# A change to a kernel

A Trainium2 kernel in Tile for eight cores. Each change is traced through the code before it is run; then its result is given, and at the end why.

## The inputs

From the reference program:

~~~python
kernel_name = 'mk_adj_preln_d2_adj_128_8f1b4a'
~~~

The reference program's inputs, by name, type and shape, before any split over the cores:

~~~text
x: bfloat16 [16, 1024, 128]
adj: bfloat16 [1024, 1024]
L0_gnn_weight: bfloat16 [128, 128]
L0_gnn_bias: bfloat16 [128]
L1_gnn_w3_w: bfloat16 [128, 256]
L1_gnn_w3_b: bfloat16 [128]
L1_gnn_u3_w: bfloat16 [128, 128]
L1_gnn_u3_b: bfloat16 [128]
L1_gnn_w4_w: bfloat16 [128, 256]
L1_gnn_w4_b: bfloat16 [128]
L1_gnn_w5_w: bfloat16 [128, 256]
L1_gnn_w5_b: bfloat16 [128]
L1_gnn_u5_w: bfloat16 [128, 128]
L1_gnn_u5_b: bfloat16 [128]
~~~

## The kernel

This version passes the check below.

~~~python
from contextlib import ExitStack
from concourse import bass, mybir
from concourse.libnrt import ArmIdentity
from concourse.masks import make_identity
from concourse.kernels.custom_comms.operand import get_peer_info
BF = mybir.dt.bfloat16
F16 = mybir.dt.float16
F32 = mybir.dt.float32
ENG = mybir.EngineType
ACT = mybir.ActivationFunctionType
ALU = mybir.AluOpType
EPS = 1e-5
N, D, NB, NT, NH = 1024, 128, 2, 8, 2
HN = N // NH
CH = 256
STEPS = 5
CORES = 8
ARMS = 128
def input_shard_spec():
    return {"x": (("core_a", "core_b", "hbm"), None, None)}
def kernel(tc, ins, outs):
    nc = tc.nc
    x, adj, out = ins["x"][:, :, :], ins["adj"][:, :], outs[0][:, :, :]
    pe, dve, act, pool, sp = nc.tensor, nc.vector, nc.scalar, nc.gpsimd, nc.sync
    with ExitStack() as es:
        cst = es.enter_context(tc.tile_pool(name="cst", bufs=1))
        wk = es.enter_context(tc.tile_pool(name="wk", bufs=3))
        ps = es.enter_context(tc.tile_pool(name="ps", bufs=1, space=bass.MemoryType.PSUM))
        ident = cst.tile([128, 128], BF, name="ident")
        identh = cst.tile([128, 128], F16, name="identh")
        make_identity(nc, identh[:])
        make_identity(nc, ident[:])
        eps = cst.tile([128, 1], F32, name="eps")
        nhalf = cst.tile([128, 2], F32, name="nhalf")
        warm = cst.tile([128, 1], F32, name="warm")
        dve.memset(eps[:], EPS)
        dve.memset(nhalf[:], -0.5)
        act.activation(out=warm[:], in_=eps[:], func=ACT.Sqrt)
        xs = [cst.tile([128, NT, D], BF, name=f"xs{b}") for b in range(NB)]
        adjT = [cst.tile([128, NT, HN], BF, name=f"adjT{hf}") for hf in range(NH)]
        x_v = x.rearrange("b (t p) d -> b p t d", p=128)
        w0 = cst.tile([128, D], BF, name="w0")
        w3 = cst.tile([128, 2 * D], BF, name="w3")
        w4 = cst.tile([128, 2 * D], BF, name="w4")
        w5 = cst.tile([128, 2 * D], BF, name="w5")
        u3 = cst.tile([128, D], BF, name="u3")
        u5 = cst.tile([128, D], BF, name="u5")
        b0 = cst.tile([128, D], BF, name="b0")
        bias = cst.tile([128, 5], BF, name="bias")
        sp.dma_start(out=xs[0][:, 0:4], in_=x_v[0, :, 0:4])
        sp.dma_start(out=xs[0][:, 4:8], in_=x_v[0, :, 4:8])
        sp.dma_start(out=xs[1][:], in_=x_v[1])
        sp.dma_start(out=b0[:], in_=ins["L0_gnn_bias"][:].rearrange("(a d) -> a d", a=1).broadcast_to([128, D]))
        sp.dma_start(out=w0[:], in_=ins["L0_gnn_weight"][:, :])
        for i in range(N // CH):
            sp.dma_start_transpose(out=adjT[i // 2][:, :, (i % 2) * CH:(i % 2 + 1) * CH], in_=adj[i * CH:(i + 1) * CH, :])
        for t, n in ((w4, "L1_gnn_w4_w"), (w5, "L1_gnn_w5_w"), (w3, "L1_gnn_w3_w"),
                     (u3, "L1_gnn_u3_w"), (u5, "L1_gnn_u5_w")):
            sp.dma_start(out=t[:], in_=ins[n][:, :])
        for i, n in enumerate(("w3_b", "w4_b", "w5_b", "u3_b", "u5_b")):
            sp.dma_start(out=bias[:, i:i + 1], in_=ins["L1_gnn_" + n][:].rearrange("(d a) -> d a", a=1))
        h0 = [cst.tile([128, NT, D], F16, name=f"h0{b}") for b in range(NB)]
        xb = cst.tile([128, NB, NT, D], F32, name="xb")
        x1 = cst.tile([128, NB, NT, D], F32, name="x1")
        hN = [[[cst.tile([128, 4, D], F16, name=f"hN{i}{b}{hf}") for hf in range(NH)] for b in range(NB)] for i in range(2)]
        hT = [[cst.tile([128, HN], F16, name=f"hT{b}{hf}") for hf in range(NH)] for b in range(NB)]
        class LN:
            def __init__(self, n, src, dst):
                self.n, self.src, self.dst = n, src, dst
                self.st = wk.tile([128, n, 6], F32, name=f"st{n}")
                self.mv = wk.tile([128, n, 2], F32, name=f"mv{n}")
                self.sd = wk.tile([128, n], F32, name=f"sd{n}")
                self.rs = wk.tile([128, n], F32, name=f"rs{n}")
                self.nm = wk.tile([128, n], F32, name=f"nm{n}")
            def bn(self, it):
                for i in it:
                    dve.bn_stats(out=self.st[:, i, :], in_=self.src(i))
            def aggr(self, it):
                for i in it:
                    dve.bn_aggr(out=self.mv[:, i, :], in_=self.st[:, i, :])
            def stats(self, it):
                self.bn(it)
                self.aggr(it)
            def sqrt(self):
                act.activation(out=self.sd[:], in_=self.mv[:, :, 1], func=ACT.Sqrt, bias=eps[:])
            def rstd_pool(self):
                pool.tensor_scalar_add(self.sd[:], self.mv[:, :, 1], EPS)
                pool.tensor_tensor(out=self.rs[:], in0=self.sd[:], in1=nhalf[:, :self.n], op=ALU.pow)
            def nmean(self):
                dve.scalar_tensor_tensor(out=self.nm[:], in0=self.mv[:, :, 0], scalar=-1.0, in1=self.rs[:],
                                         op0=ALU.mult, op1=ALU.mult)
            def rstd(self):
                dve.reciprocal(self.rs[:], self.sd[:])
            def coef(self):
                self.rstd()
                self.nmean()
            def norm_act(self, it):
                for i in it:
                    act.activation(out=self.dst(i), in_=self.src(i), func=ACT.Relu, bias=self.nm[:, i:i + 1],
                                   scale=self.rs[:, i:i + 1])
            def norm_ts(self, eng, it):
                for i in it:
                    if eng is pool:
                        pool.tensor_scalar(self.dst(i), self.src(i), self.rs[:, i:i + 1], self.nm[:, i:i + 1], op0=ALU.mult, op1=ALU.add)
                    else:
                        dve.tensor_scalar(self.dst(i), self.src(i), self.mv[:, i, 0:1], self.rs[:, i:i + 1], op0=ALU.subtract, op1=ALU.mult)
        mg, mt, ln2 = {}, {}, {}
        def mm(b, i, ks=range(NT), order=range(NT)):
            if (b, i) not in mg:
                mg[b, i] = ps.tile([128, 2, CH], F32, name=f"mg{b}{i}", tag=(("M0", "M1", "G0", "G1"), ("C0", "C1", "T0", "T1"))[b][i])
            for k in ks:
                pe.matmul(mg[b, i][:, 0], lhsT=h0[b][:, k], rhs=adjT[i // 2][:, k, (i % 2) * CH:(i % 2 + 1) * CH],
                          start=(k == order[0]), stop=(k == order[-1]))
        def mcopy(b, i):
            mt[b, i] = wk.tile([128, CH], BF, name="mT0")
            act.copy(mt[b, i][:], mg[b, i][:, 0])
        def w0_mm(b, i):
            for j in range(2):
                js = slice(j * 128, (j + 1) * 128)
                pe.matmul(mg[b, i][:, 1, js], lhsT=mt[b, i][:, js], rhs=w0[:], start=True, stop=True)
        def relu(b, i):
            h = hN[0][b][i // 2][:, 2 * (i % 2):2 * (i % 2) + 2]
            dve.tensor_scalar_max(h, h, 0.0)
        def x1_add(b, i):
            dve.tensor_add(x1[:, b, 2 * i:2 * i + 2], mg[b, i][:, 1].rearrange("p (t d) -> p t d", d=D), xb[:, b, 2 * i:2 * i + 2])
            ln2[b, i] = LN(2, lambda j: x1[:, b, 2 * i + j], lambda j: hN[0][b][i // 2][:, 2 * (i % 2) + j])
            ln2[b, i].stats(range(2))
        def xb_add(b, hf):
            pool.tensor_add(xb[:, b, hf * 4:hf * 4 + 4], xs[b][:, hf * 4:hf * 4 + 4],
                            b0[:].rearrange("p (a d) -> p a d", a=1).broadcast_to([128, 4, D]))
        w3s = cst.tile([128, D], F32, name="w3s")
        w4s = cst.tile([128, D], F32, name="w4s")
        wb = cst.tile([128, 3, D], F16, name="wb")
        bzp = cst.tile([128, 3], F32, name="bzp")
        bz = cst.tile([128, 3], F32, name="bz")
        wh = cst.tile([128, 3, 128], F16, name="wh")
        ub = cst.tile([128, 2, 128], BF, name="ub")
        def weights_pool():
            pool.tensor_add(w4s[:], w4[:, 0:D], w4[:, D:2 * D])
            pool.tensor_copy(wb[:, 0], w4s[:])
            pool.tensor_add(wb[:, 2], w5[:, 0:D], w5[:, D:2 * D])
            pool.tensor_add(w3s[:], w3[:, 0:D], w3[:, D:2 * D])
            pool.tensor_sub(wb[:, 1], w3s[:], w4s[:])
            pool.tensor_add(bzp[:, 1:2], bias[:, 1:2], bias[:, 3:4])
            pool.tensor_add(bzp[:, 0:1], bias[:, 0:1], bias[:, 3:4])
            pool.tensor_add(bzp[:, 2:3], bias[:, 2:3], bias[:, 4:5])
        def u_t():
            pb = ps.tile([128, 2, 128], BF, name="wpb", tag="M0")
            for j, u in enumerate((u3, u5)):
                pe.transpose(pb[:, j], u[:], ident[:])
            act.copy(ub[:], pb[:])
        ph = {}
        def w_t_mm():
            ph[0] = ps.tile([128, 3, 128], F16, name="wph", tag="G0")
            for j in range(3):
                pe.transpose(ph[0][:, j], wb[:, j], identh[:])
        def w_t_copy():
            act.copy(wh[:], ph[0][:])
        def h_t(b, hf):
            sp.dma_start_transpose(out=hT[b][hf][:].rearrange("p (a b) -> p a b", b=128),
                                   in_=hN[0][b][hf][:].rearrange("p a b -> p (a b)"))
        wT = {"w4": wh[:, 0], "wd": wh[:, 1], "w5": wh[:, 2], "u3": ub[:, 0], "u5": ub[:, 1]}
        class Unit:
            def __init__(self, s, b, hf):
                self.s, self.b, self.hf, self.h, self.done = s, b, hf, hT[b][hf][:], set()
                tags = "MGM" if s == 0 and b == 0 else "CGC" if s == 0 else "MGC"
                self.tag = {n: f"{g}{hf}" for n, g in zip("MGC", tags)}
            def psum(self, n):
                return ps.tile([128, HN], F32, name=n, tag=self.tag[n])[:]
            def prod(self, ts):
                hn = hN[self.s % 2][self.b]
                for t in ts:
                    if t == 0:
                        self.M = self.psum("M")
                    pe.matmul(self.M, lhsT=hn[t // 4][:, t % 4, :], rhs=adjT[self.hf][:, t, :], start=(t == 0), stop=(t == NT - 1))
            def copy(self):
                self.mT = wk.tile([128, HN], BF, name="mT")
                if self.s == 0:
                    act.copy(self.mT[:], self.M)
                else:
                    dve.tensor_copy(self.mT[:], self.M)
            def gate(self):
                self.G = self.psum("G")
                pe.matmul(self.G, lhsT=wT["u3"], rhs=self.h, start=True, stop=False)
                pe.matmul(self.G, lhsT=wT["w4"], rhs=self.mT[:], start=False, stop=True)
            def reset(self):
                self.r = wk.tile([128, HN], F16, name="r")
                act.activation(out=self.r[:], in_=self.G, func=ACT.Sigmoid, bias=bz[:, 1:2])
            def rest(self):
                s, b, hf, h = self.s, self.b, self.hf, self.h
                rh, z, hv, df = (wk.tile([128, HN], F16, name=n) for n in ("rh", "z", "hv", "df"))
                dve.tensor_mul(rh[:], self.r[:], h)
                pe.matmul(self.G, lhsT=wT["wd"], rhs=self.mT[:], start=False, stop=True, skip_group_check=True)
                act.activation(out=z[:], in_=self.G, func=ACT.Sigmoid, bias=bz[:, 0:1])
                C = self.psum("C")
                pe.matmul(C, lhsT=wT["w5"], rhs=self.mT[:], start=True, stop=False)
                pe.matmul(C, lhsT=wT["u5"], rhs=rh[:], start=False, stop=True)
                act.activation(out=hv[:], in_=C, func=ACT.Tanh, bias=bz[:, 2:3])
                dve.tensor_sub(df[:], hv[:], h)
                dve.tensor_mul(df[:], df[:], z[:])
                dve.tensor_add(h, df[:], h)
                hnext = hN[(s + 1) % 2][b][hf][:]
                if s < STEPS - 2 or b == 0:
                    sp.dma_start_transpose(out=hnext, in_=h)
                else:
                    T = ps.tile([128, HN], F16, name="T", tag=f"T{hf}")
                    for j in range(4):
                        pe.transpose(T[:, j * 128:(j + 1) * 128], h[:, j * 128:(j + 1) * 128], identh[:])
                    dve.tensor_copy(hnext, T[:].rearrange("p (t d) -> p t d", d=D))
            def finish(self):
                for n, f in (("prod", lambda: self.prod(range(NT))), ("copy", self.copy), ("gate", self.gate),
                             ("reset", self.reset), ("rest", self.rest)):
                    if n not in self.done:
                        f()
        first = [Unit(0, 0, hf) for hf in range(NH)]
        first[0].done = {"prod"}
        first[1].done = {"prod", "copy", "gate", "reset"}
        with tc.manual_schedule(engines={ENG.PE, ENG.DVE, ENG.Activation, ENG.Pool}):
            wp = ps.tile([128, 128], F32, name="wp", tag="T1")
            for j in range(17):
                pe.matmul(wp[:], lhsT=ident[:], rhs=xs[1][:, 0], start=True, stop=True)
            A, B = 0, 1
            R4 = range(4)
            la = [LN(4, lambda i, o=o: xs[0][:, o + i], lambda i, o=o: h0[0][:, o + i]) for o in (0, 4)]
            lb = [LN(4, lambda i, o=o: xs[1][:, o + i], lambda i, o=o: h0[1][:, o + i]) for o in (0, 4)]
            la[0].stats(R4)
            la[0].sqrt()
            la[1].bn(R4)
            la[0].coef()
            la[1].aggr(R4)
            la[0].norm_act((0, ))
            la[0].norm_ts(pool, (2, 3))
            la[1].sqrt()
            la[0].norm_act((1, ))
            lb[0].bn((0, ))
            la[1].coef()
            la[1].norm_act((3, ))
            la[1].norm_ts(pool, (2, ))
            la[1].norm_ts(dve, (0, 1))
            dve.tensor_scalar_max(h0[0][:, 2:7], h0[0][:, 2:7], 0.0)
            xb_add(0, 0)
            lb[0].bn((1, 2, 3))
            lb[0].aggr(R4)
            mm(A, 0)
            lb[0].sqrt()
            lb[1].bn((0, 1))
            lb[0].coef()
            lb[0].norm_act((0, 1))
            lb[0].norm_ts(pool, (2, 3))
            lb[1].bn((2, 3))
            lb[1].aggr(R4)
            lb[1].sqrt()
            mcopy(A, 0)
            dve.tensor_scalar_max(h0[1][:, 2:4], h0[1][:, 2:4], 0.0)
            lb[1].coef()
            mm(A, 1)
            lb[1].norm_act((3, ))
            lb[1].norm_ts(dve, (0, 1, 2))
            mcopy(A, 1)
            xb_add(0, 1)
            xb_add(1, 0)
            dve.tensor_scalar_max(h0[1][:, 4:7], h0[1][:, 4:7], 0.0)
            ready = (0, 1, 2, 3, 7, 4, 5, 6)
            mm(B, 0, ready[:4], ready)
            w0_mm(A, 0)
            mm(B, 1, ready[:4], ready)
            mm(B, 0, ready[4:5], ready)
            w0_mm(A, 1)
            mm(B, 0, ready[5:], ready)
            x1_add(A, 0)
            mcopy(B, 0)
            ln2[A, 0].sqrt()
            xb_add(1, 1)
            mm(A, 2)
            x1_add(A, 1)
            mcopy(A, 2)
            ln2[A, 1].sqrt()
            mm(B, 1, ready[4:], ready)
            ln2[A, 0].coef()
            ln2[A, 0].norm_act(range(2))
            w0_mm(A, 2)
            w0_mm(B, 0)
            mm(A, 3)
            x1_add(A, 2)
            mcopy(A, 3)
            ln2[A, 1].coef()
            first[1].prod(range(0, 2))
            w0_mm(A, 3)
            ln2[A, 2].sqrt()
            ln2[A, 1].norm_act(range(2))
            x1_add(A, 3)
            h_t(A, 0)
            mcopy(B, 1)
            ln2[A, 2].coef()
            ln2[A, 3].sqrt()
            ln2[A, 2].norm_act(range(2))
            mm(B, 2)
            first[1].prod(range(2, 3))
            w0_mm(B, 1)
            ln2[A, 3].coef()
            mcopy(B, 2)
            ln2[A, 3].norm_act(range(2))
            h_t(A, 1)
            x1_add(B, 0)
            weights_pool()
            mm(B, 3)
            u_t()
            first[1].prod(range(3, 5))
            w0_mm(B, 2)
            w_t_mm()
            mcopy(B, 3)
            x1_add(B, 1)
            ln2[B, 0].sqrt()
            w_t_copy()
            ln2[B, 1].sqrt()
            ln2[B, 0].coef()
            ln2[B, 0].norm_act(range(2))
            first[1].prod(range(5, 8))
            first[0].prod(range(0, 1))
            w0_mm(B, 3)
            first[0].prod(range(1, 8))
            first[1].copy()
            x1_add(B, 2)
            ln2[B, 1].coef()
            ln2[B, 2].sqrt()
            act.activation(out=warm[:], in_=eps[:], func=ACT.Sigmoid)
            act.copy(bz[:], bzp[:])
            ln2[B, 1].norm_ts(pool, range(2))
            x1_add(B, 3)
            ln2[B, 3].rstd_pool()
            relu(B, 1)
            h_t(B, 0)
            first[1].gate()
            first[1].reset()
            ln2[B, 2].rstd()
            ln2[B, 2].norm_ts(dve, range(2))
            relu(B, 2)
            ln2[B, 3].norm_ts(dve, range(2))
            relu(B, 3)
            h_t(B, 1)
        x1d = [tc.dram_tile([N, D], F32, name=f"x1d{b}") for b in range(NB)]
        x1p = [cst.tile([128, N // CH, 2, D], F32, name=f"x1p{b}") for b in range(NB)]
        for b in range(NB):
            sp.dma_start(out=x1d[b][:, :].rearrange("(t p) d -> p t d", p=128), in_=x1[:, b])
            sp.dma_start(out=x1p[b][:], in_=x1d[b][:, :].rearrange("(c p t) d -> p c t d", p=128, t=2))
        for s in range(STEPS - 1):
            for b in range(NB):
                for hf in range(NH):
                    u = first[hf] if s == 0 and b == 0 else Unit(s, b, hf)
                    u.finish()
        s = STEPS - 1
        every = [cst.tile([128, CORES, CH], BF, name=f"every{i}") for i in range(NB * N // CH + 1)]
        for e in every:
            pool.tensor_copy(e[:, 1, 0:1], hN[s % 2][1][0][:, 0, 0:1])
        ops, pieces = {}, []
        bank = {}
        def psum(i, c):
            if (i, c) not in bank:
                n = "MGCT"[i]
                f16 = i == 3 and not chunks[c][0]
                bank[i, c] = ps.tile([128, CH], F16 if f16 else F32, name=f"{n}l{c}", tag=f"{n}{c % 2}")
            return bank[i, c]
        chunks = [(b, hf, lo, w) for b in range(NB) for hf in range(NH) for lo, w in
                  (((0, 256), (256, 128), (384, 128)) if b == hf == 1 else ((0, 256), (256, 256)))]
        def chunk(c, b, hf, lo, w):
            sl, fr = slice(lo, lo + w), slice(0, w)
            c0, k = lo // CH * CH, (hf * HN + lo) // CH
            pp = slice((lo - c0) // 2, (lo - c0 + w) // 2)
            h = hT[b][hf][:, sl]
            mT, r, rh, z, hv, df = (cst.tile([128, w], BF if n == "mT" else F16, name=f"{n}{c}")
                                    for n in ("mT", "r", "rh", "z", "hv", "df"))
            res = every[c][:, 0]
            pieces.append((b, k, pp, res))
            f = w / 256
            t_pe, t_act, t_dve = 0.131 * f, 0.143 + 0.215 * f, 0.068 + 0.134 * f
            def op(name, eng, dur, deps, emit):
                ops[c, name] = (eng, dur, [(c, d) if isinstance(d, str) else d for d in deps], emit)
            def mm(i, w_, rhs, **kw):
                pe.matmul(psum(i, c)[:, fr], lhsT=wT[w_], rhs=rhs, **kw)
            def prod(t):
                pe.matmul(psum(0, c)[:, fr], lhsT=hN[s % 2][b][t // 4][:, t % 4, :], rhs=adjT[hf][:, t, sl],
                          start=(t == 0), stop=(t == NT - 1))
            def tr(t):
                o = psum(3, c)[pp, t * 128:(t + 1) * 128]
                if b:
                    pe.matmul(o, lhsT=df[:, t::2], rhs=identh[:], start=True, stop=False)
                    pe.matmul(o, lhsT=hv[:, t::2], rhs=identh[:], start=False, stop=True)
                else:
                    pe.transpose(o, hv[:, t::2], identh[:])
            def old(name):
                return [(c - 2, name)] if c > 1 else []
            for t in range(NT):
                op(f"M{t}", "PE", t_pe, [f"M{t - 1}"] if t else old("cp"), lambda t=t: prod(t))
            op("cp", "ACT", 0.16 + 0.104 * f, ["M7"], lambda: act.copy(mT[:], psum(0, c)[:, fr]))
            op("u3", "PE", t_pe, old("z"), lambda: mm(1, "u3", h, start=True, stop=False))
            op("w4", "PE", t_pe, ["cp", "u3"], lambda: mm(1, "w4", mT[:], start=False, stop=True))
            op("r", "ACT", t_act, ["w4"], lambda: act.activation(out=r[:], in_=psum(1, c)[:, fr], func=ACT.Sigmoid, bias=bz[:, 1:2]))
            op("rh", "DVE", t_dve, ["r"], lambda: dve.tensor_mul(rh[:], r[:], h))
            op("wd", "PE", t_pe, ["r"], lambda: mm(1, "wd", mT[:], start=False, stop=True, skip_group_check=True))
            op("z", "ACT", t_act, ["wd"], lambda: act.activation(out=z[:], in_=psum(1, c)[:, fr], func=ACT.Sigmoid, bias=bz[:, 0:1]))
            op("w5", "PE", t_pe, ["cp"] + old("hv"), lambda: mm(2, "w5", mT[:], start=True, stop=False))
            op("u5", "PE", t_pe, ["w5", "rh"], lambda: mm(2, "u5", rh[:], start=False, stop=True))
            op("hv", "ACT", t_act, ["u5"], lambda: act.activation(out=hv[:], in_=psum(2, c)[:, fr], func=ACT.Tanh, bias=bz[:, 2:3]))
            if b:
                op("zh", "DVE", t_dve, ["z"], lambda: dve.tensor_mul(df[:], z[:], h))
                op("df", "DVE", t_dve, ["zh"], lambda: dve.tensor_sub(df[:], h, df[:]))
                op("h", "DVE", t_dve, ["hv", "z"], lambda: dve.tensor_mul(hv[:], z[:], hv[:]))
            else:
                op("df", "DVE", t_dve, ["hv"], lambda: dve.tensor_sub(df[:], hv[:], h))
                op("zv", "DVE", t_dve, ["df", "z"], lambda: dve.tensor_mul(df[:], df[:], z[:]))
                op("h", "DVE", t_dve, ["zv"], lambda: dve.tensor_add(hv[:], df[:], h))
            for t in range(2):
                op(f"T{t}", "PE", 0.131 if b else 0.066, ["h", "df"] + ([f"T{t - 1}"] if t else old("res")), lambda t=t: tr(t))
            op("res", "DVE", 0.335, ["T0", "T1"], lambda: dve.tensor_add(
                res[pp].rearrange("p (t d) -> p t d", d=D),
                psum(3, c)[pp].rearrange("p (t d) -> p t d", d=D), x1p[b][pp, k]))
        for c, x in enumerate(chunks):
            chunk(c, *x)
        def schedule():
            gap = {"PE": 0.19, "ACT": 0.17, "DVE": 0.14}
            def lag(d, o):
                e = ops[d][0]
                return gap[e] if e != ops[o][0] else 0.125 if e == "DVE" else 0.0
            users = {o: [u for u in ops if o in ops[u][2]] for o in ops}
            path, store = {}, 0.0
            stores = {}
            for c in reversed(range(len(chunks))):
                store += 1.46 * chunks[c][3] / 256
                stores[c] = store
            def tail(o):
                if o not in path:
                    path[o] = ops[o][1] + max([tail(u) + lag(o, u) for u in users[o]] +
                                              ([3.3 + stores[o[0]]] if o[1] == "res" else []))
                return path[o]
            free = {"PE": 0.0, "ACT": 0.0, "DVE": 0.0}
            start, end, left = {}, {}, list(ops)
            while left:
                best = None
                for o in left:
                    eng, dur, deps, _ = ops[o]
                    if any(d not in end for d in deps):
                        continue
                    key = (max([free[eng]] + [end[d] + lag(d, o) for d in deps]), -tail(o))
                    if best is None or key < best[0]:
                        best = (key, o)
                o = best[1]
                start[o], end[o] = best[0][0], best[0][0] + ops[o][1]
                free[ops[o][0]] = end[o]
                left.remove(o)
            return sorted(ops, key=lambda o: start[o])
        with tc.manual_schedule(engines={ENG.PE, ENG.DVE, ENG.Activation}):
            for o in schedule():
                ops[o][3]()
        pa_of = {}
        for k in range(ARMS):
            a = ArmIdentity(k, n=ARMS)
            pa_of[a.logical] = a.pa
        out_v = out.rearrange("(r b) (c p t) d -> b c p r (t d)", b=NB, p=128, t=2)
        with tc.collective(replica_groups=[list(range(CORES))], sems=len(pieces), shared_outs=[e[:, 1:] for e in every]) as cc:
            for arm in tc.SwitchCoreId([ENG.Pool, ENG.SP], n=ARMS):
                rank = arm.logical % CORES
                root = pa_of[arm.logical - rank]
                if rank == 0:
                    cc.wait_entry_barrier(synchronizes=[])
                for i, (b, c, ps_, res) in enumerate(pieces):
                    if rank:
                        peer = get_peer_info(arm.pa, root)
                        cc.remote_dma(every[i][ps_, rank, :], res[ps_], remote_sem=cc.sems[i], pid=peer.peer_pid,
                                      routing_id=peer.peer_routing_id, dma_engine_mask=peer.peer_dma_mask)
                    else:
                        total = sum(bin(get_peer_info(pa_of[arm.logical + k], root).peer_dma_mask).count("1")
                                    for k in range(1, CORES))
                        cc.wait_inc(cc.sems[i], total, acquire=[every[i][ps_, 1:]])
                        sp.dma_start(out=out_v[b, c, ps_], in_=every[i][ps_])
~~~

## The check

Each version is built for the chip and then run in the instruction-level simulator with its race detector on. The run must end, and the outputs must be finite and agree with the reference within bounds. A version can fail by a data race, a semaphore race, a deadlock, NaN or inf, wrong values, a read of memory that it has not written, or a refusal by the build. The simulator fills memory that was never written with NaN and refuses most reads of bytes that still belong to an earlier tile. Tile gives a tile its slot at its first write; tiles of one tag take their slots in the order in which the code first writes them, while other ready work may be reordered; a deadlock over slots is found when the kernel is built.

## Change 1, to the kernel above

~~~diff
--- before.py
+++ after.py
@@ -179,25 +179,37 @@
                     act.copy(self.mT[:], self.M)
                 else:
                     dve.tensor_copy(self.mT[:], self.M)
-            def gate(self):
+            def u3(self):
                 self.G = self.psum("G")
                 pe.matmul(self.G, lhsT=wT["u3"], rhs=self.h, start=True, stop=False)
+            def w4(self):
                 pe.matmul(self.G, lhsT=wT["w4"], rhs=self.mT[:], start=False, stop=True)
+            def tile(self, n):
+                return wk.tile([128, HN], F16, name=n)
             def reset(self):
-                self.r = wk.tile([128, HN], F16, name="r")
+                self.r = self.tile("r")
                 act.activation(out=self.r[:], in_=self.G, func=ACT.Sigmoid, bias=bz[:, 1:2])
-            def rest(self):
+            def rh(self):
+                self.rht = self.tile("rh")
+                dve.tensor_mul(self.rht[:], self.r[:], self.h)
+            def wd(self):
+                pe.matmul(self.G, lhsT=wT["wd"], rhs=self.mT[:], start=False, stop=True, skip_group_check=True)
+            def update(self):
+                self.z = self.tile("z")
+                act.activation(out=self.z[:], in_=self.G, func=ACT.Sigmoid, bias=bz[:, 0:1])
+            def w5(self):
+                self.C = self.psum("C")
+                pe.matmul(self.C, lhsT=wT["w5"], rhs=self.mT[:], start=True, stop=False)
+            def u5(self):
+                pe.matmul(self.C, lhsT=wT["u5"], rhs=self.rht[:], start=False, stop=True)
+            def cand(self):
+                self.hv = self.tile("hv")
+                act.activation(out=self.hv[:], in_=self.C, func=ACT.Tanh, bias=bz[:, 2:3])
+            def state(self):
                 s, b, hf, h = self.s, self.b, self.hf, self.h
-                rh, z, hv, df = (wk.tile([128, HN], F16, name=n) for n in ("rh", "z", "hv", "df"))
-                dve.tensor_mul(rh[:], self.r[:], h)
-                pe.matmul(self.G, lhsT=wT["wd"], rhs=self.mT[:], start=False, stop=True, skip_group_check=True)
-                act.activation(out=z[:], in_=self.G, func=ACT.Sigmoid, bias=bz[:, 0:1])
-                C = self.psum("C")
-                pe.matmul(C, lhsT=wT["w5"], rhs=self.mT[:], start=True, stop=False)
-                pe.matmul(C, lhsT=wT["u5"], rhs=rh[:], start=False, stop=True)
-                act.activation(out=hv[:], in_=C, func=ACT.Tanh, bias=bz[:, 2:3])
-                dve.tensor_sub(df[:], hv[:], h)
-                dve.tensor_mul(df[:], df[:], z[:])
+                df = self.tile("df")
+                dve.tensor_sub(df[:], self.hv[:], h)
+                dve.tensor_mul(df[:], df[:], self.z[:])
                 dve.tensor_add(h, df[:], h)
                 hnext = hN[(s + 1) % 2][b][hf][:]
                 if s < STEPS - 2 or b == 0:
@@ -207,14 +219,12 @@
                     for j in range(4):
                         pe.transpose(T[:, j * 128:(j + 1) * 128], h[:, j * 128:(j + 1) * 128], identh[:])
                     dve.tensor_copy(hnext, T[:].rearrange("p (t d) -> p t d", d=D))
-            def finish(self):
-                for n, f in (("prod", lambda: self.prod(range(NT))), ("copy", self.copy), ("gate", self.gate),
-                             ("reset", self.reset), ("rest", self.rest)):
-                    if n not in self.done:
-                        f()
-        first = [Unit(0, 0, hf) for hf in range(NH)]
-        first[0].done = {"prod"}
-        first[1].done = {"prod", "copy", "gate", "reset"}
+            def gates(self):
+                for f in (self.copy, self.u3, self.w4, self.reset, self.rh, self.wd, self.update, self.w5, self.u5, self.cand,
+                          self.state):
+                    f()
+        second = [Unit(0, 1, hf) for hf in range(NH)]
+        U0, U1 = (Unit(0, 0, hf) for hf in range(NH))
         with tc.manual_schedule(engines={ENG.PE, ENG.DVE, ENG.Activation, ENG.Pool}):
             wp = ps.tile([128, 128], F32, name="wp", tag="T1")
             for j in range(17):
@@ -284,7 +294,7 @@
             x1_add(A, 2)
             mcopy(A, 3)
             ln2[A, 1].coef()
-            first[1].prod(range(0, 2))
+            U1.prod(range(0, 2))
             w0_mm(A, 3)
             ln2[A, 2].sqrt()
             ln2[A, 1].norm_act(range(2))
@@ -295,7 +305,7 @@
             ln2[A, 3].sqrt()
             ln2[A, 2].norm_act(range(2))
             mm(B, 2)
-            first[1].prod(range(2, 3))
+            U1.prod(range(2, 3))
             w0_mm(B, 1)
             ln2[A, 3].coef()
             mcopy(B, 2)
@@ -305,7 +315,7 @@
             weights_pool()
             mm(B, 3)
             u_t()
-            first[1].prod(range(3, 5))
+            U1.prod(range(3, 5))
             w0_mm(B, 2)
             w_t_mm()
             mcopy(B, 3)
@@ -315,29 +325,53 @@
             ln2[B, 1].sqrt()
             ln2[B, 0].coef()
             ln2[B, 0].norm_act(range(2))
-            first[1].prod(range(5, 8))
-            first[0].prod(range(0, 1))
+            U1.prod(range(5, 8))
+            U0.prod(range(0, 1))
             w0_mm(B, 3)
-            first[0].prod(range(1, 8))
-            first[1].copy()
+            U0.prod(range(1, 8))
+            U1.copy()
             x1_add(B, 2)
             ln2[B, 1].coef()
             ln2[B, 2].sqrt()
             act.activation(out=warm[:], in_=eps[:], func=ACT.Sigmoid)
             act.copy(bz[:], bzp[:])
+            U0.copy()
             ln2[B, 1].norm_ts(pool, range(2))
             x1_add(B, 3)
             ln2[B, 3].rstd_pool()
             relu(B, 1)
             h_t(B, 0)
-            first[1].gate()
-            first[1].reset()
             ln2[B, 2].rstd()
             ln2[B, 2].norm_ts(dve, range(2))
             relu(B, 2)
             ln2[B, 3].norm_ts(dve, range(2))
             relu(B, 3)
             h_t(B, 1)
+            U1.u3()
+            U1.w4()
+            U1.reset()
+            U0.u3()
+            U1.w5()
+            second[0].prod(range(4))
+            U0.w4()
+            U0.reset()
+            second[0].prod(range(4, 5))
+            U1.wd()
+            U1.update()
+            second[0].prod(range(5, 6))
+            U1.rh()
+            U1.u5()
+            U1.cand()
+            U0.w5()
+            U0.wd()
+            U0.rh()
+            second[0].prod(range(6, 7))
+            U0.u5()
+            U0.cand()
+            U0.update()
+            second[0].prod(range(7, 8))
+            U1.state()
+            U0.state()
         x1d = [tc.dram_tile([N, D], F32, name=f"x1d{b}") for b in range(NB)]
         x1p = [cst.tile([128, N // CH, 2, D], F32, name=f"x1p{b}") for b in range(NB)]
         for b in range(NB):
@@ -346,8 +380,11 @@
         for s in range(STEPS - 1):
             for b in range(NB):
                 for hf in range(NH):
-                    u = first[hf] if s == 0 and b == 0 else Unit(s, b, hf)
-                    u.finish()
+                    if s or b:
+                        u = Unit(s, b, hf) if s else second[hf]
+                        if s or hf:
+                            u.prod(range(NT))
+                        u.gates()
         s = STEPS - 1
         every = [cst.tile([128, CORES, CH], BF, name=f"every{i}") for i in range(NB * N // CH + 1)]
         for e in every:
~~~

### Trace

**Step 1. Hunks in order, no judgement.**
- Hunk 1: `gate` becomes `u3` and `w4`. `rest` becomes `rh`, `wd`, `update`, `w5`, `u5`, `cand`, `state`. `tile(n)` wraps `wk.tile([128, HN], F16, name=n)`. Buffers are r, rh, z, hv, df and the G and C PSUM tiles.
- Hunk 2: `finish` and `first` go. `gates`, `second` (Units 0,1,hf) and `U0, U1` (Units 0,0,hf) appear.
- Hunks 3 to 5: `first[1].prod` is renamed `U1.prod`.
- Hunk 6: `U0.copy()` enters the manual block. `first[1].gate/reset` leave. A tail interleaves U0, U1 and `second[0].prod`, touching M0, M1, G0, G1, C0.
- Hunk 7: the loop skips s=0,b=0, skips `prod` for `second[0]`, and calls `gates`.

**Step 2. Names.** Do the methods shadow data?
- The methods `rh`, `u3`, `w4`, `w5`, `u5` are class attributes. The instance attributes are `M, G, C, mT, r, rht, z, hv, h, s, b, hf, tag, done`.
- The product is kept in `self.rht`, so the method `rh` survives its own call. `tag` and `tile` differ.
- `u_t` reads the closure `u3`, which class scope does not hide.
- No printed line still uses `first`, `rest` or `finish`. `U0, U1 = (...)` unpacks two, since NH=2.

Names are sound.

**Step 3. Is every unit's work done exactly once?**
- U1: prod 0–1, 2, 3–4, 5–7; then copy, u3, w4, reset, w5, wd, update, rh, u5, cand, state. Eleven stages, each once.
- U0: prod 0, then 1–7; copy, u3, w4, reset, w5, wd, rh, u5, cand, update, state. Complete.
- `second[0]`: prod 0–3, 4, 5, 6, 7, which starts at t=0 and stops at t=7. In the loop at s=0, b=1, hf=0, `if s or hf` is false, so only `gates` runs.
- hf=1: `second[1].prod(range(8))`, then gates. For s=1..3, fresh Units do prod and gates.
- At s=0, b=0, `if s or b` is false.

Nothing is doubled or missing.

**Step 4. PSUM tags, one slot each.** Could a first write wait on a tile whose last reader comes later on a manual engine?
- M1: `mg[0,1]`, last read in `x1_add(A, 1)`, precedes U1.M. U1.M is last read by `U1.copy()`. Then `U1.w5()` takes M1 for C ("MGM").
- M0: `mg[0,0]`, `wpb` (read by `act.copy(ub[:], pb[:])`), U0.M (read by the new `U0.copy()`), then U0.C at `U0.w5()`. Without the copy in the block this last one would cycle, but the copy sits well before it.
- G1: `mg[0,3]` is read by `x1_add(A, 3)`; U1.G follows. G0: `mg[0,2]`, then `wph`, read by `w_t_copy()`; U0.G follows.
- C0: `mg[1,0]` is last read by `x1_add(B, 0)`; `second[0].M` follows in the tail. Afterwards `second[0].copy` frees it before `second[0].w5` takes C0 again ("CGC").
- `second[0].u3` needs G0, whose last reader is `U0.update()`, earlier in the block.

Each handover has its last reader written before the next first write.

**Step 5. Cycle across the manual queues?**
- PE tail: U1.u3, U1.w4, U0.u3, U1.w5, P0–3, U0.w4, P4, U1.wd, P5, U1.u5, U0.w5, U0.wd, P6, U0.u5, P7.
- ACT tail: U1.reset, U0.reset, U1.update, U1.cand, U0.cand, U0.update.
- DVE tail: U1.rh, U0.rh, U1.state, U0.state.
- U1.wd waits for U1.reset, which waits for U1.w4. U1.u5 waits for U1.rh, which waits for U1.reset. Even with U0.reset and U1.update ahead of U1.cand on ACT, their producers U0.w4 and U1.wd precede U1.u5 on PE.
- U0.u5 waits for U0.rh, whose DVE predecessor U1.rh needs only U1.reset. U0.cand precedes U0.update, and U0.wd precedes U0.u5 on PE.
- U1.state needs U1.cand and U1.update, both before U0.cand.

All edges point backward in code order, so no cycle forms. At s=0 `state` takes the `sp.dma_start_transpose` branch, so it adds no PE work.

**Step 6. `second[0].prod` inputs.** Who writes `hN[0][1]`?
- t=0,1 come from `ln2[B, 0].norm_act`. t=2,3 come from the Pool `norm_ts` and `relu(B, 1)`.
- t=4,5 come from `ln2[B, 2].norm_ts(dve...)` and `relu(B, 2)`; t=6,7 from the B,3 pair.

All are written above the tail, and none of them waits on a tail instruction. `h_t(B, ·)` only reads those tiles. The reads therefore see relu outputs, tracked as ordinary dependencies.

**Step 7. Accumulation bits.** Does a new interleaving break G?
- The Trainium skill's PSUM page says a start clears the bits of its whole bank and quadrants, and that a matmul without it adds where the bit is set.
- U1.G gets u3 (start), w4, then wd. Between them the starts are U0.u3 in G0, U1.w5 in M1 and P0 in C0, all other banks. U0.G: between U0.u3 and U0.wd the starts are M1, C0 and M0. U0.C: U0.wd lies between w5 and u5 but writes G0.
- C0 sees only P0..P7 until the copy.

G for z holds u3·h + w4·m + (w3−w4)·m, as before, and wd cannot pass the ACT read of G in `reset`, since the same tile orders that write after read. That also keeps engines off one bank at once.

**Step 8. Values of h.** `state` updates h in place. U1's readers of `hT[0][1]` (`u3`, `rh`) precede `U1.state`; U0's use `hT[0][0]`. `state` runs the same three DVE operations on `hv`, `z` and h.

**Step 9. SBUF rotation.** Tag mT: U1, U0, `second[0]` fill three slots; `second[1]` reuses U1's after its last reader U1.u5, wd or w5, all in the block. Tags r, rh, z, hv, df hold two each at the block's end. The old generator also named tiles by a variable `n`, with the same shapes, so space does not grow.

**Step 10. ACT and DMA.** `U0.copy()` after `act.copy(bz...)` needs U0's product, issued earlier on PE. Sigmoid and Tanh read `bz`, written just above. The states' transposes go through `sp` like `h_t`, a single transposing stream; `hN[1][0]` is first written there and read by Unit(1,0,·) later.

**Step 11. Weighing.** No fault was found. The riskiest new access is U0.C entering M0 inside the manual block, closed by `U0.copy()` placed after `act.copy(bz[:], bzp[:])`. Next is the early C0 write, closed by `x1_add(B, 0)`. The forecast is a pass, with the remaining doubt on unseen builder checks.

Verdict before the run: it passes the check (chance of passing: 92 in 100).

### Result

The version passed the check.

## Why change 1 passed

A near version read memory that it had not written, or went out of bounds:

~~~text
concourse.bass_interp.WorkerFailure: Worker process crashed during simulation: 1 (exit code 1), 2 (exit code 1), 3 (exit code 1), 4 (exit code 1), 5 (exit code 1), 6 (exit code 1), 7 (exit code 1), 8 (exit code 1)
Worker 1 raised RuntimeError: Attempt to read data for sbuf tensor hN011_157 (id: 30) accessed memory that's uninitialized
(The other workers' errors are in this exception's `raised`, and on stderr.)
~~~

From that version to this one:

~~~diff
--- before.py
+++ after.py
@@ -342,4 +342,10 @@
             relu(B, 1)
             h_t(B, 0)
+            ln2[B, 2].rstd()
+            ln2[B, 2].norm_ts(dve, range(2))
+            relu(B, 2)
+            ln2[B, 3].norm_ts(dve, range(2))
+            relu(B, 3)
+            h_t(B, 1)
             U1.u3()
             U1.w4()
@@ -354,10 +360,4 @@
             U1.update()
             second[0].prod(range(5, 6))
-            ln2[B, 2].rstd()
-            ln2[B, 2].norm_ts(dve, range(2))
-            relu(B, 2)
-            ln2[B, 3].norm_ts(dve, range(2))
-            relu(B, 3)
-            h_t(B, 1)
             U1.rh()
             U1.u5()
~~~

The place most easily broken is the reading of `hN[0][1][1]` by `second[0].prod`, now hoisted into the manual block. Tiles t=4 and 5 are first written by `ln2[B, 2].norm_ts(dve, range(2))` with `relu(B, 2)`, and t=6 and 7 by the `ln2[B, 3]` pair. In the passing version all of these stand above `U1.u3()`, so `second[0].prod(range(4, 5))` and everything after it come later in code order, and each read depends on its write. Rows t=0 to 3 lie in `hN[0][1][0]`, filled earlier by `ln2[B, 0].norm_act` and the Pool `norm_ts` with `relu(B, 1)`.

The near version put those six lines after `second[0].prod(range(5, 6))`. Products 4 and 5 were then traced before any write of their rows, so no write preceded them to wait for. Its message, "sbuf tensor hN011_157 ... uninitialized", names `hN011`, that is i=0, b=1, hf=1. The reader is likely product 4, the first read of that tile; the message does not name it. The deciding rule, that a read waits only for writes traced before it, is how the code's dependencies are built; the message confirms its effect here.

On a chip. No chip run of this version is shown, and a pass in the simulator leaves that open.

The trace in hindsight. The forecast was right. Step 6 decided it, naming the writers of t=4 to 7 above the tail. Step 9 is false: "after its last reader U1.u5, wd or w5". `u5` takes `rhs=self.rht[:]`; `mT` is read by `w4`, `w5` and `wd`, and `U1.wd()` is last. Its slot conclusion stands. Step 4's "Without the copy in the block this last one would cycle" is also false: `U0.w4` uses `self.mT`, set only in `copy`, so the build would stop there with an attribute error (not run). Step 11 ranked the M0 handover above the hoisted reads of step 6, where the near version failed. The pass settles the doubt over builder checks.

To carry over. When matmuls of a later unit are hoisted into a hand-ordered block, check for each index of the loop that the normalisation writing that slice stands earlier in the code than the product reading it.
